# A change to a kernel

A Trainium2 kernel in raw Bass. Each change is traced through the code before it is run; then its result is given, and at the end why.

## The inputs

From the reference program:

~~~python
kernel_name = 'mk_vit_tower_d1_tok_img768_r4_5d4c5c'
~~~

The reference program's inputs, by name, type and shape:

~~~text
x: float32 [16, 3, 112, 112]
L0_tok_conv1_w: float32 [64, 3, 3, 3]
L0_tok_conv1_b: float32 [64]
L0_tok_gn1_g: float32 [64]
L0_tok_gn1_b: float32 [64]
L0_tok_rconv1_w: float32 [64, 64, 3, 3]
L0_tok_rconv1_b: float32 [64]
L0_tok_gn2_g: float32 [64]
L0_tok_gn2_b: float32 [64]
L0_tok_rconv2_w: float32 [64, 64, 3, 3]
L0_tok_rconv2_b: float32 [64]
L0_tok_proj_w: float32 [192, 64, 16, 16]
L0_tok_proj_b: float32 [192]
L0_tok_row_emb: float32 [256, 192]
L0_tok_col_emb: float32 [256, 192]
L0_attn_Wqkv: float32 [192, 576]
L0_attn_bqkv: float32 [576]
L0_attn_Wproj: float32 [192, 192]
L0_attn_bproj: float32 [192]
L0_ffn_gumbel_weights: float32 [3]
L0_ffn_n1l_g: float32 [192]
L0_ffn_n1l_b: float32 [192]
L0_ffn_n1s_g: float32 [192]
L0_ffn_n1s_b: float32 [192]
L0_ffn_w_qkv: float32 [192, 576]
L0_ffn_w_proj: float32 [192, 192]
L0_ffn_b_proj: float32 [192]
L0_ffn_n2l_g: float32 [192]
L0_ffn_n2l_b: float32 [192]
L0_ffn_n2s_g: float32 [192]
L0_ffn_n2s_b: float32 [192]
L0_ffn_w_fc1: float32 [192, 768]
L0_ffn_b_fc1: float32 [768]
L0_ffn_w_fc2: float32 [768, 192]
L0_ffn_b_fc2: float32 [192]
~~~

## The kernel

This version passes the check below. Parts that the changes do not touch are left out, as marked.

~~~python
import concourse.bass as bass
from concourse import mybir
from contextlib import ExitStack
import numpy as np
F32, F16 = mybir.dt.float32, mybir.dt.float16
ALU, ACT = mybir.AluOpType, mybir.ActivationFunctionType
B, C, P, CH, E = 16, 3, 16, 64, 192
HP = 7
ROWS = B * HP
NPAT = ROWS * HP
SL, WD = 9, 18
PAD = SL * WD
HALF = 8 * P
U = 8
Q = 4
UNITS = NPAT // U
GU = 14
GROUPS = UNITS // GU
# ... lines 19 to 23 left out
WS = 64.0
EPS = 1e-5
TR = 55
DENSE = SL * P
NCH = 6
# ... lines 29 to 32 left out
class Chain:
    def __init__(self, eng, sem, base):
        self.eng, self.sem, self.at = eng, sem, base
    def did(self, ins):
        ins.then_inc(self.sem, 1)
        self.at = self.at + 1
    def wait(self):
        self.eng.wait_ge(self.sem, self.at)
def build_front(nc, a, emb, xs, ts, wrd):
    scr = nc.dram_tensor("x_planes", (12, PLANE), F16)
    wlod = nc.dram_tensor("w_lo", (128, HALF * E), F16)
    with ExitStack() as ctx:
        def sb(name, shape, dt=F32):
            return ctx.enter_context(nc.sbuf_tensor("sb_" + name, shape, dt))
        def sem(name):
            return ctx.enter_context(nc.semaphore(name))
# ... lines 49 to 54 left out
        ghl = [sb(f"ghl_{i}", [128, 2, U * PAD], F16) for i in range(2)]
        g2f = sb("g2f", [128, U, HALF])
        im = [sb(f"im_{i}", [KC, U * PAD], F16) for i in range(2)]
        rws = sb("rws", [128, 2, 6, 128], F16)
        w1s = sb("w1s", [KC, 128], F16)
        grp = sb("grp", [128, 128])
        par = sb("par", [128, 7])
        N1, N2 = (0, 1), (2, 3)
# ... lines 63 to 84 stand in the diff
        xhl = b0[0:ROWS, n:n + 12 * 7 * PAD].rearrange("p (q n) -> p q n", q=12)
        n += 12 * 7 * PAD
        fws = b0[:, n:n + 1536].rearrange("p (h t m) -> p h t m", h=2, t=6)
# ... lines 88 to 104 left out
        rc = [[ctx.enter_context(nc.psum_tensor(f"rc{i}{q}", [128, 512], F32)) for q in range(2)] for i in range(2)]
        c1 = [ctx.enter_context(nc.psum_tensor(f"c1_{q}", [128, 512], F32)) for q in range(2)]
        pj = ctx.enter_context(nc.psum_tensor("pj", [128, 512], F32))
        st = ctx.enter_context(nc.psum_tensor("st", [128, 512], F32))
        s_wld, s_xld, s_wprep, s_w1s = sem("weights_loaded"), sem("x_loaded"), sem("weights_prepared"), sem("w1_placed")
        s_cst, s_xvar, s_xstd, s_xz, s_xhl, s_xch = (sem("constants"), sem("x_var"), sem("x_std"), sem("x_zeroed"),
# ... lines 111 to 121 left out
        s_ms, s_st, s_rd = ([sem(f"{n}{s}") for s in (1, 2)] for n in ("moments", "group_means", "means_read"))
        s_dch, s_pch, s_sh = ([sem(f"{n}{s}") for s in (1, 2)] for n in ("dve_chain", "pool_chain", "affine"))
# ... lines 124 to 130 stand in the diff
            group(0, 0, True)
            with eng.Fori(0, (GROUPS - 1) // 2) as i:
# ... lines 133 to 139 left out
        def _(sp):
# ... lines 141 to 145 left out
            sp.dma_start(grp[:, :], a["grp"]).then_inc(s_wld, 16)
            def load_proj(n, p):
                sp.dma_start(stage[p], a["proj"][:, bass.ds(n * (U * DENSE), U * DENSE)]).then_inc(s_pld[p], 16)
# ... lines 149 to 167 left out
            for c in range(C):
                sp.dma_start(xs.rearrange("(r w) (c n) -> r c w n", w=7, c=C)[:, c], xt[:, c]).then_inc(s_scr, 16)
# ... lines 170 to 194 left out
            sp.dma_start(wlod.ap(), b1[:, 0:HALF * E]).then_inc(s_wst, 16)
            sp.sem_inc(s_emb, 16)
            def load_chunk(g, c):
                sp.wait_ge(s_pc, (g - 1) * NCH + c + 1)
                sp.dma_start(wlo[:, c % 2, 0:CHN[c], :].rearrange("p n e -> p (n e)"),
                             wlod.ap()[:, CHS[c] * E:(CHS[c] + CHN[c]) * E]).then_inc(s_wch[c % 2], 16)
            def group(g, b, first):
                if not first:
                    sp.wait_ge(s_wst, 16)
                for j in range(GU // 2):
# ... lines 205 to 208 left out
                    if not first and j < NCH:
                        load_chunk(g, j)
                if not first:
# ... lines 212 to 252 stand in the diff
                w = wide[s]
                ch = Chain(pool, s_pch[stage_], n * 6)
                mean, sq, (t1, t2, t3, t4, t5) = mst[s][:, 0, :], mst[s][:, 1, :], (tmp[s][:, k, :] for k in range(5))
                bias, gam, bet = (wid[:, stage_, k, 0:w] for k in range(3))
                pool.wait_ge(s_rd[stage_], n + 2)
                ch.did(gp.tensor_tensor(t1, mean, mean, ALU.mult))
                ch.did(gp.tensor_tensor(t2, mean, bias, ALU.subtract))
                ch.wait()
                ch.did(gp.tensor_tensor(t3, sq, t1, ALU.subtract))
                ch.wait()
                ch.did(gp.tensor_tensor(t5, t3, half_neg[:, 0:w], ALU.pow))
                ch.wait()
                ch.did(gp.tensor_tensor(gsc[s][:, :], t5, gam, ALU.mult))
                ch.wait()
                ch.did(gp.tensor_tensor(t4, t2, gsc[s][:, :], ALU.mult))
                ch.wait()
                gp.tensor_tensor(gsh[s][:, :], bet, t4, ALU.subtract).then_inc(s_sh[stage_], 1)
# ... lines 270 to 282 left out
        def _(act):
            def fold_step(i, p, first):
                n = 2 * i + p
                for q in range(2):
                    act.wait_ge(s_fold, 2 * n + q + 1)
                    nc.scalar.activation(whi[:, :, bass.ds(n * U + q * Q, Q)].rearrange("p n e -> p e n"),
                                         rc[p][q][:, :].rearrange("p (e n) -> p e n", e=Q),
                                         ACT.Copy, scale=1.0 / WS).then_inc(s_whi, 1)
# ... lines 291 to 293 left out
                for k, bank in enumerate((c1[0], c1[1], pj)):
                    nc.scalar.activation(tev[p][:, :, 3 * P * k:3 * P * (k + 1)],
                                         bank[0:TR, 0:384].rearrange("p (e n) -> p e n", e=U),
                                         ACT.Copy, scale=1.0 / (WS * WS)).then_inc(s_tev, 1)
# ... lines 298 to 303 left out
            def gelu1(k, q, guard=True):
                act.wait_ge(s_sh[0], k + 1)
                if guard:
                    act.wait_ge(s_sp1, k - 1)
                for m in range(Q):
                    ins = nc.scalar.activation(g1f[:, q * Q + m, :], c1[q][:, m * HALF:(m + 1) * HALF], ACT.Gelu,
                                               bias=gsh[q][:, m:m + 1], scale=gsc[q][:, m:m + 1])
                ins.then_inc(s_g1, 1)
# ... lines 312 to 321 left out
            def gelu2_at(u, q, p):
                s = N2[p]
                act.wait_ge(s_sh[1], u + 1)
                act.wait_ge(s_sp2, 2 * u + q + 1)
                for m in range(Q):
                    ins = nc.scalar.activation(g2f[:, q * Q + m, :], rc[p][q][:, m * HALF:(m + 1) * HALF], ACT.Gelu,
                                               bias=gsh[s][:, q * Q + m:q * Q + m + 1],
                                               scale=gsc[s][:, q * Q + m:q * Q + m + 1])
                ins.then_inc(s_g2, 1)
# ... lines 331 to 337 left out
        def _(pe):
# ... lines 339 to 349 left out
            def run(gen, count=None):
                last = None
                for k, last in enumerate(gen):
                    if count is not None and k + 1 == count:
                        break
                return last
            def fold_step(i, p, first):
                n = 2 * i + p
                pe.wait_ge(s_psp, 2 * n + 2)
                for q in range(2):
                    if not first:
                        pe.wait_ge(s_wlo, 2 * (n - 2) + q + 1)
                    run(bands(rc[p][q][:, :], fws, ghl[p], q)).then_inc(s_fold, 1)
# ... lines 363 to 376 left out
            def conv1(q, p):
                v = im[p][:, :].rearrange("p (g r w) -> p g r w", g=U, r=SL)
                nc.tensor.matmul(c1[q][:, :], w1s[:, :], v[:, q * Q:q * Q + Q, 0:8, 0:P], start=True, stop=True)
                nc.tensor.matmul(c1[q][0:CH, :].rearrange("p (g n) -> p g n", g=Q)[:, :, 0:P], w1s[:, 0:CH],
                                 v[:, q * Q:q * Q + Q, 8, 0:P], start=True, stop=True).then_inc(s_c1, 1)
            def means(stage_, s, n, other):
# ... lines 383 to 391 stand in the diff
                    yield nc.tensor.matmul(pj[0:G, 0:E], g2[:, b, 0, :, n], whi[:, n, :], start=(n == 0), stop=False)
                    yield nc.tensor.matmul(pj[0:G, 0:E], g2[:, b, 0, :, n], wlo[:, c % 2, n - CHS[c], :], start=False, stop=False)
                    yield nc.tensor.matmul(pj[0:G, 0:E], g2[:, b, 1, :, n], whi[:, n, :], start=False, stop=(n == HALF - 1))
            def chunk_waits(g, c):
                if c == 0:
                    pe.wait_ge(s_sp2, 2 * GU * g + 2)
                    pe.wait_ge(s_pjr, g)
                pe.wait_ge(s_wch[c % 2], 16 * ((NCH // 2) * (g - 1) + c // 2 + 1))
            def emit(u, q, p, g, b, first, im_count, s_idx=None):
                k2 = not (first and p == 0)
                pe.wait_ge(s_sp1, 2 * u + q + 1)
                pe.wait_ge(s_g2, 2 * u + q + 1)
                conv = bands(rc[p][q][:, :], rws, ghl[p], q)
# ... lines 405 to 412 left out
                means(0, N1[q], 2 * u + q + 2, u - (q == 0) if k2 else 0)
                last = run(proj)
                if last is not None and part == 3:
                    last.then_inc(s_pj if c == NCH - 1 else s_pc, 1)
                    if c == NCH - 1:
                        pe.sem_inc(s_pc, 1)
                run(conv, 4)
                if q == 1:
                    pe.wait_ge(s_im[p], im_count)
                pe.wait_ge(s_g1, 2 * u + q + 2)
                conv1(1 - q, 1 - p if q == 0 else p)
                if q == 0 and k2:
                    means(1, N2[1 - p], u - 1, 2 * u + q + 3)
                run(conv).then_inc(s_rc, 1)
            def group0(g, b, first):
                def pair(u0, j, first):
# ... lines 429 to 455 left out
            for c in range(NCH):
                chunk_waits(GROUPS, c)
                last = run(project(0, CHS[c], CHS[c] + CHN[c]))
                last.then_inc(s_pj if c == NCH - 1 else s_pc, 1)
        @block.vector
        def _(dve):
# ... lines 462 to 465 left out
            v.tensor_tensor(tst32[:, TR - 1:TR], par[:, 0:1], par[:, 6:7], ALU.add).then_inc(s_wprep, 1)
            dve.wait_ge(s_wprep, 1)
            n = 1
            for src, dst in ((rst32, rws), (fst32, fws), (tst32, tws), (w1st32, w1hl)):
                hi, lo = (dst[:, k].rearrange("p a b -> p (a b)") if len(dst.shape) == 4 else dst[:, k, :] for k in range(2))
                v.tensor_scalar(hi, src, WS, None, ALU.mult).then_inc(s_wprep, 1)
                dve.wait_ge(s_wprep, n + 1)
                v.scalar_tensor_tensor(lo, src, WS, hi, ALU.mult, ALU.subtract).then_inc(s_wprep, 1)
                n += 2
            assert n == W1_READY == W_READY
            def proj_split(i, p, first):
# ... lines 477 to 482 left out
                v.tensor_scalar(hi, src, WS, None, ALU.mult).then_inc(s_psp, 1)
                dve.wait_ge(s_psp, 2 * n + 1)
                v.scalar_tensor_tensor(lo, src, WS, hi, ALU.mult, ALU.subtract).then_inc(s_psp, 1)
# ... lines 486 to 501 left out
            for k in range(21):
                ins = v.bn_aggr(xmv[:, k, :], x6[:, k, :])
            ins.then_inc(s_xhl, 1)
            dve.wait_ge(s_xhl, 1)
            v.tensor_scalar(xsd[:, 0, :], xmv[:, :, 1], 256.0 / 255.0, None, ALU.mult).then_inc(s_xvar, 1)
# ... lines 507 to 513 left out
            v.tensor_scalar(xsd[:, 2, :], xsd[:, 1, :], 1e-6, float(P) ** 0.5, ALU.add, ALU.mult).then_inc(s_xvar, 1)
# ... lines 515 to 517 left out
            for k in range(21):
                t = xt[:, k // 7, k % 7, :]
                v.tensor_scalar(t, t, xmv[:, k, 0:1], xsd[:, 0, k:k + 1], ALU.subtract, ALU.mult).then_inc(s_xch, 1)
# ... lines 521 to 523 left out
            for q in range(6):
                c, pr = q // 2, q % 2
                src = xt[:, c].rearrange("p w (r k j) -> p w r k j", k=2, j=P)[:, :, :, pr, :]
# ... lines 527 to 529 left out
                dve.wait_ge(s_xhl, 2 * q + 2)
                v.tensor_tensor(dst[1], src, dst[0], ALU.subtract).then_inc(s_xhl, 1)
            with dve.Fori(2, FU // 2 - 1) as i:
# ... lines 533 to 540 stand in the diff
                    v.tensor_scalar(wid[:, s, k, :], one, 0.0, par[:, 3 * s + k:3 * s + k + 1], ALU.mult, ALU.add)
            v.tensor_scalar(par[:, 0:1], par[:, 0:1], WS, None, ALU.mult).then_inc(s_wid, 1)
            v.tensor_scalar(par[:, 3:4], par[:, 3:4], WS, None, ALU.mult).then_inc(s_wid, 1)
            dve.wait_ge(s_wid, 2)
            for s in range(2):
                ins = v.tensor_scalar(wid[:, s, 0, :], one, 0.0, par[:, 3 * s:3 * s + 1], ALU.mult, ALU.add)
            ins.then_inc(s_padz, 1)
# ... lines 548 to 550 left out
            v.sem_inc(s_rd[0], 1)
            v.sem_inc(s_rd[1], 1)
            v.sem_inc(s_pjr, 1)
            v.sem_inc(s_sp2, 2)
            def channel_stats(stage_, s, n0, src, at):
                for m in range(Q):
                    v.bn_stats(bn6[s][:, at + m, :], src[:, m * HALF:(m + 1) * HALF]).then_inc(s_dch[stage_], 1)
            def moments(stage_, s, n0):
                ch = Chain(dve, s_dch[stage_], n0)
# ... lines 560 to 574 stand in the diff
                hi, lo = (ghl[p][:, h, :].rearrange("p (g r w) -> p g r w", g=U, r=SL)[:, q * Q:q * Q + Q, :, 1:17]
                          for h in range(2))
                parts = ((slice(0, 128), slice(1, 8), slice(1, 8)), (slice(0, 64), slice(8, 9), slice(0, 1)),
                         (slice(64, 128), slice(0, 1), slice(0, 1)))
                for half, to, at in parts:
                    ins = v.tensor_copy(hi[half, :, to, :], src[half, :, at, :])
                ins.then_inc(s_sp1h, 1)
                dve.wait_ge(s_sp1h, k + 1)
                for half, to, at in parts:
                    ins = v.tensor_tensor(lo[half, :, to, :], src[half, :, at, :], hi[half, :, to, :], ALU.subtract)
                ins.then_inc(s_sp1, 1)
            def split2(k, q, buf, slot):
                dve.wait_ge(s_g2, k + 5)
                src = g2f[:, q * Q:q * Q + Q, :]
# ... lines 589 to 591 left out
                v.tensor_tensor(lo, src, hi, ALU.subtract).then_inc(s_sp2, 1)
            def group(g, b, first):
                def slot(u, q, p, j, head, first):
                    k = 2 * u + q
# ... lines 596 to 602 stand in the diff
                            channel_stats(1, N2[p], None, rc[p][0], 0)
                        else:
                            channel_stats(1, N2[1 - p], None, rc[1 - p][1], Q)
# ... lines 606 to 612 stand in the diff
                               (2 * GU + 2 * p + q - 3) * Q if old else j * U * 2 + (2 * p + q - 3) * Q)
                    if q == 0 and n2:
                        read_means(1, N2[1 - p], u - 1)
# ... lines 616 to 624 left out
            def tokens(g):
                dve.wait_ge(s_pj, g + 2)
                dve.wait_ge(s_emb, 16 * g + 16)
                v.tensor_scalar(tok[:, :], pj[0:G, 0:E], 1.0 / WS, None, ALU.mult).then_inc(s_pjr, 1)
            dve.wait_ge(s_c1, 2)
            channel_stats(0, 0, None, c1[0], 0)
# ... lines 631 to 637 stand in the diff
            group(0, 0, True)
            dve.wait_ge(s_wst, 16)
            with dve.Fori(0, (GROUPS - 1) // 2) as i:
                group(2 * i + 1, 1, False)
                tokens(2 * i)
                group(2 * i + 2, 0, False)
                tokens(2 * i + 1)
# ... lines 645 to 659 stand in the diff
                            d = py - ky + 1
# ... lines 661 to 676 stand in the diff
NT = 8
TI = HP * HP
NH, HS = 12, 16
HID = 4 * E
HC = E // 2
HT = NH // 2
NTOK = NT * 128
LOWEST = float(np.finfo(np.float32).min)
def build_tail(nc, a, emb, xs, wrd, out):
    with ExitStack() as ctx:
        def sb(name, shape, dt=F32):
            return ctx.enter_context(nc.sbuf_tensor("tl_" + name, shape, dt))
        def sem(name):
            return ctx.enter_context(nc.semaphore("t_" + name))
        ident = sb("ident", [128, 128])
        ones = sb("ones", [1, 128])
# ... lines 693 to 697 left out
        wr = sb("wr", [HC, 2, C * P * P + 1])
        wrT = sb("wrT", [128, 6, E])
        brow = sb("brow", [1, 5, E])
# ... lines 701 to 704 left out
        xst = sb("xst", [128, NT, C * P * P])
# ... lines 706 to 709 left out
        st6 = sb("st6", [128, NT, 6])
        mv = sb("mv", [128, NT, 2])
        ve = sb("ve", [128, NT])
        rs = sb("rs", [128, NT])
        xT = sb("xT", [HC, 2, NTOK])
        qkT = big[0:HC, 6144:6144 + 4 * NTOK].rearrange("p (m n) -> p m n", m=4)
        vt = big[:, 10240:10240 + 2 * NT * E].rearrange("p (i j n) -> p i j n", j=HT, n=2 * HS)
        kb = [sb(f"kb{i}", [HC, 2, 2, HT, TI]) for i in range(2)]
        pr = [sb(f"pr{i}", [128, NH, 64]) for i in range(2)]
        mx = [sb(f"mx{i}", [128, NH]) for i in range(2)]
# ... lines 720 to 722 left out
        y = sb("y", [128, E])
        yT = sb("yT", [HC, 2, 128])
        wqkv = [sb(f"wqkv{i}", [HC, 2, 3 * E]) for i in range(2)]
        wpr = [sb(f"wpr{i}", [HC, 2, E]) for i in range(3)]
        qb = sb("qb", [HC, 4])
        vb = sb("vb", [1, E])
        lnp = sb("lnp", [HC, 2, 8])
        w1 = sb("w1", [HC, 2, HID])
        b1 = sb("b1", [128, 6])
        w2 = sb("w2", [128, 6, E])
        w2v = sb("w2v", [128, 3, 6, E])
        gw = sb("gw", [128, 3])
        hid = [big[:, i * 3072:(i + 1) * 3072].rearrange("p (j n) -> p j n", j=6) for i in range(2)]
        bank = [ctx.enter_context(nc.psum_tensor(f"bank{i}", [128, 512], F32)) for i in range(8)]
# ... lines 737 to 741 left out
        wrt_p, wrt_c = sem("wrT_psum"), sem("wrT_copied")
        AX = mybir.AxisListType
        xt_p, xt_c, tk_p, tk_c = sem("xT_psum"), sem("xT_copied"), sem("tok_psum"), sem("tok_done")
        ln_v, ln_r, ln_x = ([sem(f"{n}{k}") for k in range(4)] for n in ("ln_var", "ln_rstd", "ln_x"))
        ln_tp, ln_tc = sem("ln_t_psum"), sem("ln_t_copied")
        vz, prp = sem("values_zeroed"), sem("gated_weights")
        qk_p, qk_c, v_p, v_c = sem("qk_psum"), sem("qk_copied"), sem("v_psum"), sem("v_copied")
        kb_r, sc_p, sc_r, ex, pt_p, pt_c = (sem("kblocks"), sem("scores"), sem("scores_shifted"), sem("exp"),
                                           sem("pT_psum"), sem("pT_copied"))
        y_p, y_c, yt_p, yt_c, o_p, o_c = (sem("y_psum"), sem("y_done"), sem("yT_psum"), sem("yT_copied"),
                                          sem("o_psum"), sem("o_added"))
# ... lines 753 to 755 left out
        def _(sp):
# ... lines 757 to 759 left out
            sp.dma_start(wr[:, :, :], wrd.rearrange("(e p) n -> p e n", e=2)).then_inc(d_tl, 16)
# ... lines 761 to 797 left out
        def _(pool):
            nc.gpsimd.memset(khalf[:, :], -0.5).then_inc(zer, 1)
            nc.gpsimd.memset(ones[:, :], 1.0).then_inc(zer, 1)
# ... lines 801 to 803 left out
            nc.gpsimd.memset(vt[:, :, :, :], 0.0).then_inc(vz, 1)
# ... lines 805 to 807 left out
            def kblocks(at, t):
# ... lines 809 to 812 left out
                for i in range(2):
                    for k in range(2):
                        src = qkT[:, 2 + k, t * 128 + 64 * i:t * 128 + 64 * i + TI]
                        ins = nc.gpsimd.tensor_tensor(
                            kb[n % 2][:, i, k, :, :], src.unsqueeze(1).broadcast_to((HC, HT, TI)),
                            hmask[:, :].unsqueeze(2).broadcast_to((HC, HT, TI)), ALU.mult)
                ins.then_inc(kb_r, 1)
# ... lines 820 to 832 left out
        def _(act):
# ... lines 834 to 888 left out
            act.wait_ge(vz, 1)
# ... lines 890 to 904 left out
        def _(pe):
            mm = nc.tensor.matmul
# ... lines 907 to 932 left out
            for t in range(NT):
# ... lines 934 to 936 left out
                if t >= 4:
                    pe.wait_ge(tk_c, t - 3)
# ... lines 939 to 943 left out
            def transposed(n, m):
                for t in range(NT):
                    pe.wait_ge(ln_x[m], t + 1)
                    if t >= 4:
                        pe.wait_ge(ln_tc, 2 * (n * NT + t - 4) + 2)
# ... lines 949 to 952 left out
            def attention(at, n_tc):
                w = wqkv[at]
                pe.wait_ge(ln_tc, n_tc)
                for m in range(4):
                    for hf in range(2):
# ... lines 958 to 960 left out
                        for k in range(2):
                            last = mm(bank[4 + n % 4][0:HC, :], w[:, k, m * HC:(m + 1) * HC],
                                      xT[:, k, 512 * hf:512 * hf + 512], start=(k == 0), stop=(k == 1))
                        last.then_inc(qk_p, 1)
                for i in range(NT):
                    if i >= 4:
                        pe.wait_ge(v_c, 3 * (NT * at + i - 3))
                    o = bank[i % 4][:, 0:E]
                    for k in range(2):
                        last = mm(o, xT[:, k, i * 128:(i + 1) * 128], w[:, k, 2 * E:3 * E], start=(k == 0),
                                  stop=(at == 1 and k == 1))
                    if at == 0:
                        last = mm(o, ones[:, :], vb[:, :], start=False, stop=True)
                    for s in range(2):
                        o = bank[i % 4][64 * s:64 * s + 64, E:2 * E]
                        for k in range(2):
                            last = mm(o, xT[:, k, i * 128 + 64 * (1 - s):i * 128 + 64 * (1 - s) + 64],
                                      w[:, k, 2 * E:3 * E], start=(k == 0), stop=(at == 1 and k == 1))
                        if at == 0:
                            last = mm(o, ones[:, 0:64], vb[:, :], start=False, stop=True)
                    last.then_inc(v_p, 1)
                def scores(t):
                    n = at * NT + t
                    pe.wait_ge(kb_r, n + 1)
                    if n >= 2:
                        pe.wait_ge(sc_r, n - 1)
                    for k in range(2):
                        for i in range(2):
                            last = mm(bank[2 * (n % 2) + k][64 * i:64 * i + 64, 0:HT * TI],
# ... lines 990 to 996 left out
                for t in range(NT + 1):
# ... lines 998 to 1024 left out
                    if t >= 1:
                        pe.wait_ge(yt_c, n)
                        small = at == 1 and t - 1 >= NT // 2
                        wp = wpr[at + small]
                        o = bank[7][:, 256:256 + E]
                        mm(o, ones[:, :], brow[:, 1 + at + small, :], start=True, stop=False)
                        for k in range(2):
                            last = mm(o, yT[:, k, :], wp[:, k, :], start=False, stop=(k == 1))
                        last.then_inc(o_p, 1)
            pe.wait_ge(d_wb, 16 * NWB)
            transposed(0, 0)
            attention(0, 2 * NT)
            transposed(1, 2)
            pe.wait_ge(prp, 1)
            attention(1, 4 * NT)
            transposed(2, 3)
            pe.wait_ge(ln_tc, 6 * NT)
# ... lines 1042 to 1072 left out
        def _(dve):
            v = nc.vector
            count = [0]
            def link(ins):
                count[0] += 1
                ins.then_inc(dch, 1)
                dve.wait_ge(dch, count[0])
            def variance(n, t, x):
                link(v.bn_stats(st6[:, t, :], x[:, t, :]))
                link(v.bn_aggr(mv[:, t, :], st6[:, t, :]))
                v.tensor_scalar(ve[:, t:t + 1], mv[:, t, 1:2], EPS, None, ALU.add).then_inc(ln_v[n], 1)
            def normed(n, t, x, dst):
                dve.wait_ge(ln_r[n], t + 1)
                v.tensor_scalar(dst[:, t, :], x[:, t, :], mv[:, t, 0:1], rs[:, t:t + 1], ALU.subtract,
                                ALU.mult).then_inc(ln_x[n], 1)
            dve.wait_ge(d_w, 16 * NW)
            dve.wait_ge(wrt_p, 4)
            v.tensor_tensor(brow[:, 0, :], bank[3][0:1, 0:E], pjb[:, :], ALU.add).then_inc(wprep, 1)
            def token(t):
                dve.wait_ge(tk_p, t + 1)
                v.tensor_tensor(h[:, t, :], bank[4 + t % 4][:, 0:E], embt[:, t, :], ALU.add).then_inc(tk_c, 1)
                dve.wait_ge(tk_c, t + 1)
# ... lines 1095 to 1098 left out
            for k in range(NT // 2):
                dve.wait_ge(d_x[k], 64 + 64 * (k == NT // 2 - 1))
                tiles = embt[:, 2 * k:2 * k + 2, :]
                for m in range(2):
                    link(v.tensor_tensor(tiles, tiles, pos[:, m, :].unsqueeze(1).broadcast_to((128, 2, E)), ALU.add))
                for t in (2 * k, 2 * k + 1):
                    token(t)
            normed(0, NT - 1, h, xn)
            dve.wait_ge(d_wb, 16 * NWB)
            for i in range(3):
                v.tensor_scalar(w2v[:, i, :, :], w2[:, :, :], gw[:, i:i + 1], None, ALU.mult)
            link(v.memset(mrow[:, :], 0.0))
            for i, c in enumerate((E, E // 2, E // 3)):
                link(v.tensor_scalar(mrow[:, 0:c], mrow[:, 0:c], gw[0:1, i:i + 1], None, ALU.add))
            link(v.tensor_tensor(brow[:, 3, :], brow[:, 2, :], mrow[:, :], ALU.mult))
            link(v.tensor_tensor(brow2[:, 1, :], brow2[:, 0, :], mrow[:, :], ALU.mult))
            link(v.tensor_scalar(wpr[2][:, :, :], wpr[1][:, :, :], gw[0:HC, 0:1], None, ALU.mult))
            for i, c in ((1, HC), (2, E // 3)):
                link(v.scalar_tensor_tensor(wpr[2][0:c, 0, 0:c], wpr[1][0:c, 0, 0:c], gw[0:c, i:i + 1],
                                            wpr[2][0:c, 0, 0:c], ALU.mult, ALU.add))
            v.sem_inc(prp, 1)
            def attention(at, x):
                def soft(t):
# ... lines 1122 to 1128 left out
                    if at == 0:
                        for k in range(2):
                            ins = v.tensor_tensor(p[:, heads[k], 0:TI], src[k],
# ... lines 1132 to 1134 left out
                    for k in range(2):
                        ins = v.tensor_reduce(m[:, heads[k]], src[k], AX.X, ALU.max)
                    link(ins)
                    for k in range(2):
                        ins = v.tensor_tensor(p[:, heads[k], 0:TI], src[k],
                                              m[:, heads[k]].unsqueeze(2).broadcast_to((128, HT, TI)), ALU.subtract)
                    ins.then_inc(sc_r, 1)
                soft(0)
                soft(1)
                for t in range(NT + 1):
# ... lines 1145 to 1152 left out
                    if t < NT:
                        dve.wait_ge(y_p, n + 1)
                        dve.wait_ge(dch, count[0])
                        v.tensor_tensor(y[:, :].rearrange("p (a b) -> p a b", a=NH),
                                        bank[6][:, 0:E].rearrange("p (a b) -> p a b", a=NH),
                                        ri[n % 2][:, :].unsqueeze(2).broadcast_to((128, NH, HS)), ALU.mult).then_inc(y_c, 1)
                    if t >= 1:
                        dve.wait_ge(o_p, n)
                        v.tensor_tensor(x[:, t - 1, :], x[:, t - 1, :], bank[7][:, 256:256 + E], ALU.add).then_inc(o_c, 1)
                        dve.wait_ge(o_c, n)
                        norms(at, t - 1)
            def norms(at, t):
# ... lines 1165 to 1173 left out
                else:
                    if t < NT:
                        variance(3, t, x2)
                    if 1 <= t <= NT:
                        normed(3, t - 1, x2, xn)
                        ins = v.tensor_tensor(h[:, t - 1, :], h[:, t - 1, :], x2[:, t - 1, :], ALU.add)
                        if t == NT:
                            link(ins)
            attention(0, h)
            norms(0, NT)
            norms(0, NT + 1)
            attention(1, x2)
            norms(1, NT)
            for half in range(2):
                for t in range(4):
                    dve.wait_ge(m_p, t + 1 if half == 0 else 12 + t + 1)
                    n = 4 * half + t
                    v.tensor_tensor(h[:, n, :], h[:, n, :], bank[4 + t][:, 0:E], ALU.add).then_inc(m_c, 1)
def build_program(nc, a, out):
    emb = nc.dram_tensor("scratch_emb", (NPAT, E), F32).ap()
    xs = nc.dram_tensor("scratch_x", (NPAT, C * P * P), F32).ap()
    ts = nc.dram_tensor("scratch_fold", (E, TR, SL * P), F32).ap()
    wrd = nc.dram_tensor("scratch_residual", (E, C * P * P + 1), F32).ap()
    build_front(nc, a, emb, xs, ts, wrd)
    build_tail(nc, a, emb, xs, wrd, out)
def layout(inp):
# ... lines 1200 to 1213 left out
    for half in range(2):
# ... lines 1215 to 1238 left out
    at = []
# ... lines 1240 to 1243 left out
    pos = np.zeros((2, 64, 2, E), tokp["row_emb"].dtype)
    for r in range(HP):
        for c in range(HP):
            pos[:, r * HP + c, 0], pos[:, r * HP + c, 1] = tokp["row_emb"][at[r]], tokp["col_emb"][at[c]]
    o["pos"] = pos.reshape(128, 2, E)
    o["proj_b"] = tokp["proj_b"][None]
    o["wqkv1"], o["wproj1"] = inp["L0_attn_Wqkv"], inp["L0_attn_Wproj"]
    o["qkb"] = inp["L0_attn_bqkv"][:2 * E].reshape(4, HC).T
    o["vb"] = inp["L0_attn_bqkv"][2 * E:][None]
    f = {k[7:]: v for k, v in inp.items() if k.startswith("L0_ffn_")}
    o["wqkv2"], o["wproj2"] = f["w_qkv"], f["w_proj"]
    ln = [f[k] for k in ("n1l_g", "n1l_b", "n1s_g", "n1s_b", "n2l_g", "n2l_b", "n2s_g", "n2s_b")]
    o["lnp"] = np.stack(ln, 1).reshape(2, HC, 8).transpose(1, 0, 2)
    o["w1"], o["w2"] = f["w_fc1"], f["w_fc2"]
    o["b1"] = f["b_fc1"].reshape(6, 128).T
    o["b2"] = f["b_fc2"][None]
    o["gw"] = np.tile(f["gumbel_weights"], (128, 1))
    o["brow"] = np.stack([inp["L0_attn_bproj"], f["b_proj"]])[None]
# ... lines 1262 to 1277 left out
~~~

## The check

Each version is built for the chip and then run in the instruction-level simulator with its race detector on. The run must end, and the outputs must be finite and agree with the reference within bounds. A version can fail by a data race, a semaphore race, a deadlock, NaN or inf, wrong values, a read of memory that it has not written, or a refusal by the build. The simulator fills memory that was never written with NaN and refuses most reads of bytes that still belong to an earlier tile.

## Change 1, to the kernel above

~~~diff
--- before.py
+++ after.py
@@ -63,22 +63,23 @@
         wide = (Q, Q, U, U)
         bn6 = [sb(f"bn6_{s}", [128, w, 6]) for s, w in enumerate(wide)]
         ms = [sb(f"ms_{s}", [128, 2, w, 2]) for s, w in enumerate(wide)]
+        msq = [sb(f"msq_{s}", [128, w, 2]) for s, w in enumerate(wide)]
         mst = [sb(f"mst_{s}", [128, 2, w]) for s, w in enumerate(wide)]
         tmp = [sb(f"tmp_{s}", [128, 5, w]) for s, w in enumerate(wide)]
         gsc = [sb(f"gsc_{s}", [128, w]) for s, w in enumerate(wide)]
         gsh = [sb(f"gsh_{s}", [128, w]) for s, w in enumerate(wide)]
         wid = sb("wid", [128, 2, 3, U])
-        eps = sb("eps", [128, 2, U])
+        zeros = sb("zeros", [128, U])
         half_neg = sb("half_neg", [128, U])
         half_pos = sb("half_pos", [128, 21])
         tok = sb("tok", [G, E])
         COL = TR // C * DENSE
         b1f = arena[0:E // 2, 1, :].bitcast(F32)
-        tc_ = [b1f[:, i * 2 * COL:(i + 1) * 2 * COL].rearrange("p (e t n) -> p e t n", e=2, n=DENSE) for i in range(2)]
-        n = 4 * COL
-        wr = b1f[:, n:n + 2 * (C * P * P + 1)].rearrange("p (e n) -> p e n", e=2)
-        n += 2 * (C * P * P + 1)
-        tbias = b1f[:, n:n + 2 * DENSE].rearrange("p (e n) -> p e n", e=2)
+        NTC = 5
+        tc_ = [b1f[:, i * COL:(i + 1) * COL].rearrange("p (t n) -> p t n", n=DENSE) for i in range(NTC)]
+        tbias = b1f[:, NTC * COL:NTC * COL + 2 * DENSE].rearrange("p (e n) -> p e n", e=2)
+        WR = C * P * P
+        wr = [f32q[0:E // 2, 0:WR + 1], g2f[0:E // 2, :, :].rearrange("p a b -> p (a b)")[:, 0:WR + 1]]
         b0, b1 = arena[:, 0, :], arena[:, 1, :]
         n = 2 * C * 7 * 256
         xt = b0[0:ROWS, 0:n].bitcast(F32).rearrange("p (c w n) -> p c w n", c=C, w=7)
@@ -124,7 +125,7 @@
         s_g1, s_sp1h, s_sp1 = sem("gelu1_done"), sem("split1_hi"), sem("split1_done")
         s_g2, s_sp2h, s_sp2 = sem("gelu2_done"), sem("split2_hi"), sem("split2_done")
         s_pc, s_pj, s_pjr, s_emb = sem("chunk_used"), sem("projected"), sem("tokens_out"), sem("emb_stored")
-        s_tc, s_tb = [sem(f"fold_colour{i}") for i in range(2)], sem("fold_bias")
+        s_tc, s_tb = [sem(f"fold_colour{i}") for i in range(NTC)], sem("fold_bias")
         s_tcd, s_wz, s_wr = sem("colour_summed"), sem("wr_sums"), sem("wr_stored")
         block = ctx.enter_context(nc.Block())
         def over_groups(eng, group):
@@ -212,41 +213,44 @@
                     sp.wait_ge(s_pjr, g + 1)
                     sp.dma_start(emb[bass.ds((g - 1) * G, G), :], tok[:, :]).then_inc(s_emb, 16)
             over_groups(sp, group)
-            def load_colour(c):
-                for e in range(2):
-                    for half in range(2):
-                        n = 27 * half + 9 * c
-                        sp.dma_start(tc_[c % 2][:, e, 9 * half:9 * half + 9, :].rearrange("p t n -> p (t n)"),
-                                     ts[e * (E // 2):(e + 1) * (E // 2), n:n + 9, :].rearrange("e t n -> e (t n)")
-                                     ).then_inc(s_tc[c % 2], 16)
+            def load_colour(m):
+                c, e = m // 2, m % 2
+                for half in range(2):
+                    n = 27 * half + 9 * c
+                    sp.dma_start(tc_[m % NTC][:, 9 * half:9 * half + 9, :].rearrange("p t n -> p (t n)"),
+                                 ts[e * (E // 2):(e + 1) * (E // 2), n:n + 9, :].rearrange("e t n -> e (t n)")
+                                 ).then_inc(s_tc[m % NTC], 16)
             sp.wait_ge(s_ts[0], 16 * (FU // 2))
             sp.wait_ge(s_ts[1], 16 * (FU // 2))
             load_chunk(GROUPS, 0)
             load_chunk(GROUPS, 1)
             for e in range(2):
                 sp.dma_start(tbias[:, e, :], ts[e * (E // 2):(e + 1) * (E // 2), TR - 1, :]).then_inc(s_tb, 16)
-            load_colour(0)
-            load_colour(1)
-            for c in range(2, NCH):
+            for m in range(4):
+                load_colour(m)
+            load_chunk(GROUPS, 2)
+            load_colour(4)
+            load_chunk(GROUPS, 3)
+            sp.wait_ge(s_tcd, 1)
+            load_colour(5)
+            for c in range(4, NCH):
                 load_chunk(GROUPS, c)
-            sp.wait_ge(s_tcd, 1)
-            load_colour(2)
             sp.wait_ge(s_tcd, C)
-            sp.dma_start(wrd.rearrange("(e p) n -> p e n", e=2), wr).then_inc(s_wr, 16)
+            for e in range(2):
+                sp.dma_start(wrd[e * (E // 2):(e + 1) * (E // 2), :], wr[e]).then_inc(s_wr, 16)
             sp.wait_ge(s_pjr, GROUPS + 1)
             sp.dma_start(emb[(GROUPS - 1) * G:NPAT, :], tok[:, :]).then_inc(s_emb, 16)
             sp.wait_ge(s_emb, 16 * GROUPS + 16)
-            sp.wait_ge(s_wr, 16)
+            sp.wait_ge(s_wr, 32)
         @block.gpsimd
         def _(pool):
             gp = nc.gpsimd
             gp.memset(half_neg[:, :], -0.5).then_inc(s_cst, 1)
             gp.memset(half_pos[:, :], 0.5).then_inc(s_cst, 1)
-            gp.memset(eps[:, 0, :], 0.0).then_inc(s_cst, 1)
-            gp.memset(eps[:, 1, :], EPS * WS * WS).then_inc(s_cst, 1)
+            gp.memset(zeros[:, :], 0.0).then_inc(s_cst, 1)
             gp.memset(zt, 0.0).then_inc(s_zero, 1)
             gp.memset(xhl.bitcast(F32), 0.0).then_inc(s_xz, 1)
-            pool.wait_ge(s_cst, 4)
+            pool.wait_ge(s_cst, 3)
             pool.wait_ge(s_xvar, 1)
             gp.tensor_tensor(xsd[:, 1, :], xsd[:, 0, :], half_pos[0:ROWS, :], ALU.pow).then_inc(s_xstd, 1)
             def norm(stage_, s, n):
@@ -383,9 +387,8 @@
                 pe.wait_ge(s_ms[stage_], n + 1)
                 pe.wait_ge(s_rd[stage_], n + 1)
                 pe.wait_ge(s_rd[1 - stage_], other + 1)
-                for k in range(2):
-                    last = nc.tensor.matmul(st[:, 0:2 * wide[s]], grp[:, :], ms[s][:, :, :, k], start=(k == 0), stop=(k == 1))
-                last.then_inc(s_st[stage_], 1)
+                nc.tensor.matmul(st[:, 0:4 * wide[s]], grp[:, :], ms[s][:, :, :, :].rearrange("p a b k -> p (a b k)"),
+                                 start=True, stop=True).then_inc(s_st[stage_], 1)
             def project(b, n0, n1):
                 for n in range(n0, n1):
                     c = max(k for k in range(NCH) if CHS[k] <= n)
@@ -533,8 +536,8 @@
                 fold_pair(i)
             for p in range(2):
                 w_lo(FU // 2 - 1, p)
-            one = eps[:, 0, :]
-            dve.wait_ge(s_cst, 4)
+            one = zeros[:, :]
+            dve.wait_ge(s_cst, 3)
             for s in range(2):
                 v.tensor_scalar(wid[:, s, 0, :], one, 0.0, par[:, 3 * s:3 * s + 1], ALU.mult, ALU.add)
                 for k in (1, 2):
@@ -560,15 +563,15 @@
                 ch.wait()
                 b6 = bn6[s][:, :, :].rearrange("p g (e k) -> p g e k", e=2)
                 ch.did(v.tensor_scalar(ms[s][:, 0, :, :], b6[:, :, :, 1], par[:, 3 * stage_:3 * stage_ + 1], None, ALU.add))
+                ch.did(v.tensor_scalar(ms[s][:, 1, :, :], b6[:, :, :, 2], 2.0 / HALF, EPS * WS * WS, ALU.mult, ALU.add))
+                dve.wait_ge(s_dch[stage_], ch.at - 1)
+                ch.did(v.tensor_tensor(msq[s][:, :, :], ms[s][:, 0, :, :], ms[s][:, 0, :, :], ALU.mult))
                 ch.wait()
-                ch.did(v.tensor_tensor(ms[s][:, 1, :, :], ms[s][:, 0, :, :], ms[s][:, 0, :, :], ALU.mult))
-                ch.wait()
-                v.scalar_tensor_tensor(ms[s][:, 1, :, :], b6[:, :, :, 2], 2.0 / HALF, ms[s][:, 1, :, :], ALU.mult,
-                                       ALU.add).then_inc(s_ms[stage_], 1)
+                v.tensor_tensor(ms[s][:, 1, :, :], ms[s][:, 1, :, :], msq[s][:, :, :], ALU.add).then_inc(s_ms[stage_], 1)
             def read_means(stage_, s, n):
                 dve.wait_ge(s_st[stage_], n + 1)
-                v.tensor_tensor(mst[s][:, :, :], st[:, 0:2 * wide[s]].rearrange("p (a b) -> p a b", a=2),
-                                eps[:, :, 0:wide[s]], ALU.add).then_inc(s_rd[stage_], 1)
+                v.tensor_reduce(mst[s][:, :, :], st[:, 0:4 * wide[s]].rearrange("p (a b k) -> p a b k", a=2, k=2),
+                                mybir.AxisListType.X, ALU.add).then_inc(s_rd[stage_], 1)
             def split1(k, q, p):
                 dve.wait_ge(s_g1, k + 1)
                 src = g1f[:, q * Q:q * Q + Q, :].rearrange("p g (r w) -> p g r w", w=P)
@@ -596,7 +599,7 @@
                     n2 = not (first and p == 0 and q == 0)
                     dve.wait_ge(s_c1, k + 4)
                     channel_stats(0, N1[q], None, c1[q], 0)
-                    moments(0, N1[q], 6 * (k + 2) + 4)
+                    moments(0, N1[q], 7 * (k + 2) + 4)
                     if n2:
                         dve.wait_ge(s_rc, k)
                         if q == 1:
@@ -606,7 +609,7 @@
                     read_means(0, N1[q], k + 2)
                     split1(k + 1, 1 - q, p if q == 0 else 1 - p)
                     if q == 0 and n2:
-                        moments(1, N2[1 - p], 10 * (u - 1) + 8)
+                        moments(1, N2[1 - p], 11 * (u - 1) + 8)
                     if not (first and p == 0) and not (first and p == 1 and q == 0):
                         old = head and 2 * p + q < 3
                         split2(k - 3, 1 - q, 1 - b if old else b,
@@ -631,7 +634,7 @@
             moments(0, 0, 4)
             dve.wait_ge(s_c1, 3)
             channel_stats(0, 1, None, c1[1], 0)
-            moments(0, 1, 10)
+            moments(0, 1, 11)
             read_means(0, 0, 0)
             read_means(0, 1, 1)
             split1(0, 0, 0)
@@ -645,15 +648,17 @@
             K = 2 * UNITS
             dve.wait_ge(s_rc, K)
             channel_stats(1, N2[1], None, rc[1][1], Q)
-            moments(1, N2[1], 10 * (UNITS - 1) + 8)
+            moments(1, N2[1], 11 * (UNITS - 1) + 8)
             read_means(1, N2[1], UNITS - 1)
             for k in (K - 3, K - 2, K - 1):
                 split2(k, k % 2, 0, (2 * GU + k - K) * Q)
             dve.wait_ge(s_pj, GROUPS)
-            v.memset(wr, 0.0).then_inc(s_wz, 1)
-            n = 1
+            for e in range(2):
+                v.memset(wr[e], 0.0).then_inc(s_wz, 1)
+            n = 2
             for c in range(C):
-                dve.wait_ge(s_tc[c % 2], 16 * 4 * (c // 2 + 1))
+                for m in (2 * c, 2 * c + 1):
+                    dve.wait_ge(s_tc[m % NTC], 32 * (m // NTC + 1))
                 for ky in range(3):
                     for kx in range(3):
                         for py in range(2):
@@ -661,16 +666,17 @@
                             half, off = (0, (d + 1) // 2) if d % 2 else (1, d // 2)
                             lo, hi = max(0, kx - 1), min(P, P + kx - 1)
                             for e in range(2):
-                                T = tc_[c % 2][:, e].rearrange("p t (s x) -> p t s x", x=P)
-                                o = wr[:, e, c * P * P:(c + 1) * P * P].rearrange("p (r k x) -> p r k x", k=2, x=P)
+                                T = tc_[(2 * c + e) % NTC].rearrange("p t (s x) -> p t s x", x=P)
+                                o = wr[e][:, c * P * P:(c + 1) * P * P].rearrange("p (r k x) -> p r k x", k=2, x=P)
                                 o = o[:, :, py, lo:hi]
-                                dve.wait_ge(s_wz, max(1, n - 1))
+                                dve.wait_ge(s_wz, n - 1)
                                 v.tensor_tensor(o, o, T[:, 9 * half + 3 * ky + kx, off:off + 8, lo - kx + 1:hi - kx + 1],
                                                 ALU.add).then_inc(s_wz, 1)
                                 n += 1
                 if c == 0:
                     dve.wait_ge(s_tb, 32)
-                    v.tensor_reduce(wr[:, :, C * P * P:], tbias[:, :, :].unsqueeze(2), mybir.AxisListType.X, ALU.add)
+                    for e in range(2):
+                        v.tensor_reduce(wr[e][:, WR:WR + 1], tbias[:, e, :], mybir.AxisListType.X, ALU.add)
                 dve.wait_ge(s_wz, n)
                 v.sem_inc(s_tcd, 1)
             tokens(GROUPS - 1)
~~~

### Trace

1. The hunks, in order.
- Buffers: adds `msq[s]`; `eps` becomes `zeros`; `tc_` becomes five buffers of `COL` floats in `b1f`, `tbias` after them; `wr` becomes two views, in `f32q` and `g2f`.
- Semaphores: `s_tc` grows from 2 to 5.
- SP tail: `load_colour(m)`, new load order, two `wrd` stores, `s_wr` 32.
- Pool: three `s_cst` memsets.
- PE `means`: one matmul into `st[:, 0:4 * wide[s]]`.
- DVE: `one = zeros`, `s_cst` 3.
- `moments`: three `did`, `msq`; `read_means` becomes a `tensor_reduce`.
- Chain bases 6 to 7, 10 to 11, in four places.
- DVE tail: two memsets, `n = 2`, `s_tc` waits, `s_wz` wait `n - 1`, two bias reduces.

2. Space. `COL = 55 // 3 * 144 = 2592`. Old end: 4·2592 + 1538 + 288 = 12194 floats. New end: 5·2592 + 288 = 13248 floats, 52992 bytes. `b1[:, 0:HALF * E]` holds 24576 halves, 49152 bytes, and `b0` holds at least 10752 + 13608 + 1536 = 25896 halves before the elided views, 51792 bytes. The row must reach 26496 halves; the `arena` declaration is left out, so this is not decided. `wr[1]` needs 769 floats of the 1024 in `g2f`. The shape of `f32q` is left out. Five semaphores replace two.

3. `s_cst`. Pool increments it by `half_neg`, `half_pos`, `zeros`: 3. Both waits ask 3.

4. Stage 0 chain on `s_dch[0]`. Per unit: 4 `bn_stats` plus 3 `did` = 7. First call: base 4, `ch.wait()` at 4; the two `tensor_scalar` give 5 and 6; `wait_ge(ch.at - 1)` asks 5, the write of `ms[s][:, 0]` that `msq` reads; `msq` gives 7; `ch.wait()` asks 7, which covers the write of `ms[s][:, 1]` and of `msq`. Second call: 7 + 4 = 11, matching `moments(0, 1, 11)`. Unit k + 2 has base 7(k + 2) + 4: k = 0 gives 18 = 14 + 4. Can the wait for 5 be met by another increment? All increments come from DVE, whose queue the Trainium skill's page "PSUM — Partial Sum Buffer" calls strict FIFO; value 5 needs one of two increments, and the passing `ms` chain gives no contrary count. The wait sits on the issuing engine with two increments outstanding, a mild risk noted for the last step.

5. Stage 1 chain. Per unit 8 `bn_stats` plus 3 = 11; base 11(u − 1) + 8. The `bn_stats` of the next unit for `rc[p][0]` come at q = 1, after `moments` at q = 0, so u − 1 = 0 has base 8, u − 1 = 1 has 19, and the last has 11·97 + 8 = 1075, as the tail line computes.

6. Reuse of `msq[s]` and `ms[s]`. The next write of `msq[s]` follows `ch.wait()` and the `s_st` wait of `read_means`, which follows `s_ms` of the final add that read it. `ms[s][:, 1]` is rewritten two units later, after `read_means` has waited for the matmul that read it.

7. `means`. Output is 16 or 32 columns of `st`, one bank, `start=True`, contiguous moving operand. `read_means` reduces over k into `mst[s]` of shape [128, 2, w]; one PSUM input on DVE is legal. Arithmetic: the old code summed both k through `grp` and then added eps once, so `grp` averages over the group and both halves, its weights summing to one half per k. Eps added to each k column then yields eps·(½ + ½) = eps, provided `grp` averages; the mean `mst[:, 0]` being used directly as a mean supports that. The value is preserved.

8. `load_colour`. m = 0..4 each increment `s_tc[m]` by 2·16 = 32; m = 5 goes to slot 0, reaching 64. DVE waits: c = 0 slots 0, 1 at 32; c = 1 slots 2, 3 at 32; c = 2 slot 4 at 32, slot 0 at 64. `load_colour(5)` follows `s_tcd >= 1`, raised after `dve.wait_ge(s_wz, n)` of colour 0. Rows `n:n + 9` and the `e` halves match the old ones. Deadlock? `s_tcd` 1 needs `s_pj >= GROUPS`, then `load_colour(0)`, `load_colour(1)` and `tbias`, all issued earlier. Chunks 4 and 5 now wait for it, but only `tokens(GROUPS - 1)` needs them, at the end. No cycle.

9. Do the loads overwrite `b1` early? SP waited `s_wst` in its groups, so the `wlod` store has landed. Where `wlo` chunk slots live is left out.

10. `s_wz`. Memsets give 1 and 2, n = 2. First add, e = 0, waits 1: memset of `wr[0]`. It gives 3. e = 1, n = 3, waits 2: memset of `wr[1]`. Next e = 0, n = 4, waits 3, its predecessor. The alternation holds through all colours.

11. `wr[1]` in `g2f`. Last writer is `gelu2_at`; last readers are the three tail `split2` calls on DVE, just before the memset. Each `split2` waits `s_g2` at k + 5, so ACT's writes are complete. The reads are the question. The last call, k = K − 1 = 195, q = 1, reads `g2f[:, 4:8, :]`, flat columns 512 to 1023, all partitions; its final `tensor_tensor(lo, src, hi)` raises `s_sp2` to 2 + 196 = 198. The memset writes columns 0 to 768, overlapping 512 to 768. The only wait between them is `dve.wait_ge(s_pj, GROUPS)`. In the old code `wr` lay in `b1f` and needed no such order.

12. Does `s_pj >= 7` imply `s_sp2 >= 198`? `tokens(g)` waits `s_pj >= g + 2`, so there is an initial 1, and 7 marks the projection of group 5, done during group 6. That projection waited `s_sp2 >= 2·14·6 + 2 = 170`. The wait for 198 is `chunk_waits(GROUPS, 0)`, whose projection gives 8. So the memset is not ordered by any semaphore after the last `split2` read. The first `split2` hi/lo wait (lines left out) covers earlier calls at most; nothing follows the last subtract. This is a same-engine write after read. The Trainium skill's page "VectorE: DVE Perf Modes" warns that the drain does not make a same-engine read after write safe; of write after read it does not say. On an in-order queue the read starts first, and the memset of `wr[0]` intervenes. The printed code has unguarded same-engine pairs elsewhere, such as `wid[:, s, 0, :]`, but that does not settle it; the FIFO order of step 4 is the only thing ordering the pair.

13. `wr[0]` in `f32q`. Its other users are left out. The name suggests a DVE scratch for the splits or `w_lo`, which cannot be confirmed.

14. Bias reduces and stores. The reduces carry no increment, but later adds of colours 1 and 2 and the waits on `s_wz` precede `s_tcd >= 3`, after which SP stores both halves; `s_wr` reaches 32.

15. Weighing. Counts, shapes and arithmetic close. Open points: the memset of `wr[1]` over bytes the last `split2` read, ordered by DVE program order alone; the unseen `arena` width; the wait at `ch.at - 1`. None is a certain fault. The riskiest new access is `v.memset(wr[e], 0.0)` on `g2f`, closed against ACT by `dve.wait_ge(s_g2, k + 5)` and against DVE's own read by queue order. The forecast is a pass, with a data race as the likeliest failure.

Verdict before the run: it passes the check (chance of passing: 57 in 100).

### Result

The version failed with a data race.

~~~text
RaceCondition: Single-core race (core 0)
WRITE(sb_g2f) without proper synchronization with prior op READ(sb_g2f) which is DVE instruction #4831, but this WRITE is only synchronized with DVE instructions through #4830.
Prior Instruction I-8421 : DVE TensorTensor wait:S[split2_hi]>=196 out=[dt.float16@sb_arena_set+28160:[[57344, 128], [1, 512]]] in=[dt.float32@sb_g2f_set+512:[[1024, 128], [1, 512]], dt.float16@sb_arena_set+13824:[[57344, 128], [1, 512]]] op=AluOpType.subtract  update:S[split2_done]++1
Current Instruction I-8424 : DVE Memset out=[dt.float32@sb_g2f_set:[[1024, 96], [1, 769]]] mode=Const constant=0  update:S[wr_sums]++1
~~~

## Trying a fix

Step 12 found it: I-8421, DVE #4831, is the last `split2` subtract reading `g2f`; I-8424 is `v.memset(wr[1], 0.0)`, synchronized only through #4830. `split2_hi` 196 covers the copy, not the subtract; a DVE wait for `s_sp2` at 2 + K = 198 is missing.

~~~diff
--- before.py
+++ after.py
@@ -654,4 +654,5 @@
                 split2(k, k % 2, 0, (2 * GU + k - K) * Q)
             dve.wait_ge(s_pj, GROUPS)
+            dve.wait_ge(s_sp2, K + 2)
             for e in range(2):
                 v.memset(wr[e], 0.0).then_inc(s_wz, 1)
~~~

`s_sp2` starts at 2 and gains one per `split2`, so 198 is reached exactly when the last subtract has finished. `chunk_waits(GROUPS, 0)` asks the same 198, and all increments precede the new wait on DVE, so no deadlock follows. The remaining risk is a fault hidden later in the tail: the colour loads into `b1f`, the `wr` views, or the values after the changed eps sum. Chance of passing: 88 in 100.

The patched version passed the check.

The run confirms that the wait for `s_sp2` at 198 closes the reported pair and that no later fault fails the check; the patched version was not run on a chip. The patch cures the fault. It also holds back `v.memset(wr[0], 0.0)`, which could stay ahead of the wait if the wait stood between the two memsets. Calling the hi write a "copy" guesses at left-out lines.

## Why change 1 failed

The deciding rule comes from the message: this write after a read on the same engine needs a wait that covers the read, and queue order does not count for it. In the kernel before the change the same `split2` and `s_pj` lines were safe because `wr` lay in `b1f`, not in `g2f`.

Harm on a chip is unclear. The Trainium skill's page "VectorE: DVE Perf Modes" gives its measurements for a same-engine read after write, which is not this case.

The trace in hindsight. Steps 11 and 12 found the exact pair, and their numbers 170 and 198 hold. Step 15 then closed it "against DVE's own read by queue order". This assumed that FIFO issue and one intervening memset count as ordering; issue order is not completion. The printed code guards most of its same-engine pairs with waits (`Chain`, `link`, `s_wz`), and the missing wait was certain on every schedule.

Step 12's example of an unguarded pair is false: the second write of `wid[:, s, 0, :]` follows `dve.wait_ge(s_wid, 2)`, which waits on later DVE instructions. The general remark holds for a neighbouring pair: `par[:, 0:1]` and `par[:, 3:4]` are rewritten with no wait after the first `wid` writes read them as scalar operands. The check passed with that pair in place, and the printed text does not show why it drew no report. Step 12 also understates the hi/lo wait, which covers the hi write of the last call itself and leaves only the subtract uncovered.

The other open points were not faults, since the patched version keeps them and passed. The arena stride of 57344 halves in the message likely gives 28672 per row, above the 26496 needed. The wait at `ch.at - 1` drew no report.

To carry over. When a raw Bass change moves a buffer onto another tensor's bytes, find the last reader of those bytes and check that a wait or, for a compute instruction, an explicit drain before the first new write covers that reader's completion; a wait can cover it, for example, through its own increment or, for a compute instruction, that of a later compute instruction on its engine. This holds even when both instructions run on DVE, because the race detector did not accept queue order here.
